# Router logits of the routed batches computed as column tiles in the attention output bank, then turned back

A Trainium2 kernel in Tile, reviewed for correctness before it was run.

## The reference

~~~python
import numpy as np
import jax
import jax.numpy as jnp
def _softmax(x, axis=-1):
    return jax.nn.softmax(x, axis=axis)
def _gelu(x):
    return jax.nn.gelu(x, approximate=True)
def _silu(x):
    return jax.nn.silu(x)
def _sigmoid(x):
    return jax.nn.sigmoid(x)
def _layernorm(x, axis=-1, eps=1e-05):
    m = jnp.mean(x, axis=axis, keepdims=True)
    v = jnp.var(x, axis=axis, keepdims=True)
    return (x - m) / jnp.sqrt(v + eps)
def _scatter_add(tgt, idx, src, axis=0):
    return tgt.at[idx].add(src)
def _segment_sum(src, seg, n):
    return jax.ops.segment_sum(src, seg, n)
kernel_name = 'mk_sandwich_d1_jaxref_r8_e8cfbd'
def setup_inputs(seed: int=0):
    np.random.seed(seed)
    _w = jnp.asarray
    def _L0_attn_setup():
        import jax, jax.numpy as jnp
        import numpy as np
        NUM_HEADS = 16
        key = jax.random.key(seed)
        ks = jax.random.split(key, 11)
        B, S, D = (4, 128, 128)
        M = 128
        hd = D // NUM_HEADS
        s = 0.02
        return {'x': jax.random.normal(ks[0], (B, S, D), jnp.float32), 'Wq': jax.random.normal(ks[1], (D, D), jnp.float32) * s, 'bq': jax.random.normal(ks[2], (D,), jnp.float32) * s, 'Wk': jax.random.normal(ks[3], (D, D), jnp.float32) * s, 'bk': jax.random.normal(ks[4], (D,), jnp.float32) * s, 'Wv': jax.random.normal(ks[5], (D, D), jnp.float32) * s, 'bv': jax.random.normal(ks[6], (D,), jnp.float32) * s, 'Wo': jax.random.normal(ks[7], (D, D), jnp.float32) * s, 'bo': jax.random.normal(ks[8], (D,), jnp.float32) * s, 'rel_k': jax.random.normal(ks[9], (2 * M + 1, hd), jnp.float32), 'rel_v': jax.random.normal(ks[10], (2 * M + 1, hd), jnp.float32)}
    _L0_attn_in = _L0_attn_setup()
    def _L0_ffn_setup():
        import jax, jax.numpy as jnp
        import numpy as np
        E = 16
        H = 128
        F = 256
        TOP_K = 1
        B, S = (2, 128)
        key = jax.random.key(seed)
        ks = jax.random.split(key, 7)
        s = 0.02
        return {'hidden_states': jax.random.normal(ks[0], (B, S, H), jnp.float32), 'w_router': jax.random.normal(ks[1], (E, H), jnp.float32) * s, 'gate_up_proj': jax.random.normal(ks[2], (E, H, 2 * F), jnp.float32) * s, 'down_proj': jax.random.normal(ks[3], (E, F, H), jnp.float32) * s, 'w_gate': jax.random.normal(ks[4], (F, H), jnp.float32) * s, 'w_up': jax.random.normal(ks[5], (F, H), jnp.float32) * s, 'w_down': jax.random.normal(ks[6], (H, F), jnp.float32) * s}
    _L0_ffn_in = _L0_ffn_setup()
    _d = {'L0_attn_x': _L0_attn_in['x'], 'L0_attn_Wq': _L0_attn_in['Wq'], 'L0_attn_bq': _L0_attn_in['bq'], 'L0_attn_Wk': _L0_attn_in['Wk'], 'L0_attn_bk': _L0_attn_in['bk'], 'L0_attn_Wv': _L0_attn_in['Wv'], 'L0_attn_bv': _L0_attn_in['bv'], 'L0_attn_Wo': _L0_attn_in['Wo'], 'L0_attn_bo': _L0_attn_in['bo'], 'L0_attn_rel_k': _L0_attn_in['rel_k'], 'L0_attn_rel_v': _L0_attn_in['rel_v'], 'L0_ffn_w_router': _L0_ffn_in['w_router'], 'L0_ffn_gate_up_proj': _L0_ffn_in['gate_up_proj'], 'L0_ffn_down_proj': _L0_ffn_in['down_proj'], 'L0_ffn_w_gate': _L0_ffn_in['w_gate'], 'L0_ffn_w_up': _L0_ffn_in['w_up'], 'L0_ffn_w_down': _L0_ffn_in['w_down']}
    _x0 = _d['L0_attn_x']
    _d['L0_attn_x'] = jax.random.normal(jax.random.fold_in(jax.random.key(seed), 1), (16, 512, 128), dtype=_x0.dtype)
    del _x0
    return _d
def reference(L0_attn_x, L0_attn_Wq, L0_attn_bq, L0_attn_Wk, L0_attn_bk, L0_attn_Wv, L0_attn_bv, L0_attn_Wo, L0_attn_bo, L0_attn_rel_k, L0_attn_rel_v, L0_ffn_w_router, L0_ffn_gate_up_proj, L0_ffn_down_proj, L0_ffn_w_gate, L0_ffn_w_up, L0_ffn_w_down):
    def _L0_attn_ref(x, Wq, bq, Wk, bk, Wv, bv, Wo, bo, rel_k, rel_v):
        import jax, jax.numpy as jnp
        import numpy as np
        NUM_HEADS = 16
        B, S, D = x.shape
        H = NUM_HEADS
        hd = D // H
        M = (rel_k.shape[0] - 1) // 2
        def proj(W, b):
            return (x @ W.T + b).reshape(B, S, H, hd).transpose(0, 2, 1, 3)
        q = proj(Wq, bq)
        k = proj(Wk, bk)
        v = proj(Wv, bv)
        r = jnp.arange(S)
        idx = jnp.clip(r[None, :] - r[:, None], -M, M) + M
        rpk = rel_k[idx]
        rpv = rel_v[idx]
        content = jnp.einsum('bhqd,bhkd->bhqk', q, k)
        relative = jnp.einsum('bhqd,qkd->bhqk', q, rpk)
        scores = (content + relative) / jnp.sqrt(jnp.float32(hd))
        w = jax.nn.softmax(scores, axis=-1)
        out = jnp.einsum('bhqk,bhkd->bhqd', w, v) + jnp.einsum('bhqk,qkd->bhqd', w, rpv)
        out = out.transpose(0, 2, 1, 3).reshape(B, S, D)
        return out @ Wo.T + bo
    def _L0_ffn_ref(hidden_states, w_router, gate_up_proj, down_proj, w_gate, w_up, w_down):
        import jax, jax.numpy as jnp
        import numpy as np
        E = 16
        H = 128
        F = 256
        TOP_K = 1
        B, S = (2, 128)
        b, s, h = hidden_states.shape
        x = hidden_states.reshape(-1, h)
        logits = x @ w_router.T
        _, top_idx = jax.lax.top_k(logits, TOP_K)
        mask = jax.nn.one_hot(top_idx, E, dtype=logits.dtype).sum(axis=1)
        scores = jax.nn.sigmoid(logits) * mask
        masked_inputs = scores.T[:, :, None] * x[None, :, :]
        gate_up = jnp.einsum('eth,ehf->etf', masked_inputs, gate_up_proj)
        gate, up = jnp.split(gate_up, 2, axis=-1)
        expert_out = jnp.einsum('etf,efh->eth', up * jax.nn.silu(gate), down_proj)
        shared = jax.nn.silu(x @ w_gate.T) * (x @ w_up.T) @ w_down.T
        out = shared + expert_out.sum(axis=0)
        return out.reshape(b, s, h)
    x = L0_attn_x
    x = x + _layernorm(_L0_attn_ref(_layernorm(x, axis=-1), L0_attn_Wq, L0_attn_bq, L0_attn_Wk, L0_attn_bk, L0_attn_Wv, L0_attn_bv, L0_attn_Wo, L0_attn_bo, L0_attn_rel_k, L0_attn_rel_v), axis=-1)
    x = x + _layernorm(_L0_ffn_ref(_layernorm(x, axis=-1), L0_ffn_w_router, L0_ffn_gate_up_proj, L0_ffn_down_proj, L0_ffn_w_gate, L0_ffn_w_up, L0_ffn_w_down), axis=-1)
    return x
_drawn_inputs = setup_inputs
def setup_inputs(seed=0):
    import zlib
    import numpy as np
    out = dict(_drawn_inputs(seed))
    spreads = {}
    factors = {'L0_attn_bq': 3.688, 'L0_attn_Wk': 4.338, 'L0_attn_bk': 8.0}
    for name, (base, spread) in spreads.items():
        noise = np.random.default_rng([zlib.crc32(name.encode()), seed]).standard_normal(out[name].shape)
        drawn = base * np.exp(spread * noise) if base else spread * noise
        out[name] = jnp.asarray(drawn.astype(out[name].dtype))
    for name, factor in factors.items():
        out[name] = (out[name] * factor).astype(out[name].dtype)
    return out
~~~

## The kernel before

This version passed the check below.

Parts that the change does not touch are left out, as marked.

~~~python
import math
from contextlib import ExitStack
import concourse.bass as bass
import concourse.tile as tile
from concourse import mybir
from concourse.masks import make_identity
from concourse._compat import with_exitstack
F32 = mybir.dt.float32
I32 = mybir.dt.int32
AF = mybir.ActivationFunctionType
ALU = mybir.AluOpType
AX = mybir.AxisListType
PSUM = bass.MemoryType.PSUM
DRAM = bass.MemoryType.DRAM
P = 128
S = 512
D = 128
H = 16
HD = 8
M = 128
NR = 2 * M + 1
NKT = S // P
HG = 4
HH = H // HG
TQ = 8
NC = P // 32
NE = 16
FF = 256
EPS = 1e-5
NBLK = 79
SURE = 73
PW = 133
FAR = 16384
class InOrder:
    def __init__(self, tc, engine):
        self.tc, self.engine = tc, engine
    def __getattr__(self, name):
        op = getattr(self.engine, name)
        return lambda *a, **k: self.tc.keep_in_program_order(op(*a, **k))
@with_exitstack
def relative_attention_then_moe(
    ctx: ExitStack,
    tc: tile.TileContext,
    x, WqT, bq, WkT, bk, WvT, bv, WoT, bo, rel_kT, rel_v,
    w_routerT, gate_up, down, w_gateT, w_upT, w_downT,
    out,
):
    nc = tc.nc
    B = x.shape[0]
    NT = B * NKT
    qscale = 1.0 / math.sqrt(HD)
    const = ctx.enter_context(tc.tile_pool(name="const", bufs=1))
    dram = ctx.enter_context(tc.tile_pool(name="dram", bufs=1, space=DRAM))
    ident = const.tile([P, P], F32, name="ident")
    make_identity(nc, ident)
    mhalf = const.tile([P, 16], F32, name="mhalf")
    nc.gpsimd.memset(mhalf, -0.5)
    x_sb, y_sb, mv_y = {}, {}, {}
    def rstd_of(pool, mv, n, tag, eng, root=nc.gpsimd):
        ve = pool.tile([P, n], F32, tag=f"{tag}_ve", name=f"{tag}_ve")
        eng.tensor_scalar_add(ve, mv[:, :, 1], EPS)
        rs = pool.tile([P, n], F32, tag=f"{tag}_rs", name=f"{tag}_rs")
        root.tensor_tensor(rs, ve, mhalf[:, 0:n], ALU.pow)
        return rs
    def stats(pool, mv, src, tag, eng):
        st = pool.tile([P, 6], F32, tag=f"{tag}_st", name=f"{tag}_st")
# ... lines 67 to 71 left out
    with ExitStack() as actx:
        wp = actx.enter_context(tc.tile_pool(name="attn_w", bufs=1))
        dp = actx.enter_context(tc.tile_pool(name="attn_dram", bufs=1, space=DRAM))
        bp = actx.enter_context(tc.tile_pool(name="attn_batch", bufs=2))
        up = actx.enter_context(tc.tile_pool(name="attn_unit", bufs=2))
        sp = actx.enter_context(tc.tile_pool(name="attn_small", bufs=4))
        ps_s = actx.enter_context(tc.tile_pool(name="ps_s", bufs=5, space=PSUM))
        ps_t = actx.enter_context(tc.tile_pool(name="ps_t", bufs=2, space=PSUM))
        ps_o = actx.enter_context(tc.tile_pool(name="ps_o", bufs=1, space=PSUM))
        pe, act, dve, sp_q, pool = (InOrder(tc, e) for e in (nc.tensor, nc.scalar, nc.vector, nc.sync, nc.gpsimd))
        def load_x(b):
            x_sb[b] = bp.tile([P, NKT, D], F32, tag="x", name=f"x_sb{b}", bufs=4)
            for n in range(NKT):
                sp_q.dma_start(
                    x_sb[b][n * 32 : (n + 1) * 32], x[b, n * P : (n + 1) * P].rearrange("(c q) d -> q c d", q=32)
                )
        load_x(0)
        wq = wp.tile([P, D], F32, name="wq")
        wk = wp.tile([P, D], F32, name="wk")
        wv = wp.tile([P, D], F32, name="wv")
        wo = wp.tile([P, D], F32, name="wo")
        bq_c = wp.tile([P, 1], F32, name="bq_c")
        bk_c = wp.tile([P, 1], F32, name="bk_c")
        bv_r = wp.tile([P, H, HD], F32, name="bv_r")
        bo_r = wp.tile([P, D], F32, name="bo_r")
        kend = wp.tile([P, 2], F32, name="kend")
        vend = wp.tile([P, 2, HD], F32, name="vend")
        LR = 511
        rext = wp.tile([HD, LR], F32, name="rext")
# ... lines 101 to 109 left out
        for i in range(2):
            sp_q.dma_start(
                kend[:, i : i + 1], bass.AP(rel_kT.tensor, rel_kT.offset + i * (NR - 1), [[0, H], [NR, HD], [1, 1]])
            )
        act.mul(bq_c, bq_c, qscale)
        bk_hi = wp.tile([P, 1], F32, name="bk_hi")
        relk = wp.tile([P, 504], F32, name="relk")
        kext = dp.tile([HD, LR], F32, name="kext")
        v_lo = wp.tile([P, H, HD], F32, name="v_lo")
        v_hi = wp.tile([P, H, HD], F32, name="v_hi")
        vext = dp.tile([LR, HD], F32, name="vext")
        relv = wp.tile([P, 384, HD], F32, name="relv")
        wo_h = wp.tile([P, D], F32, name="wo_h")
        def relative_keys():
            dve.tensor_copy(rext[:, 0:127], rext[:, 127:128].to_broadcast([HD, 127]))
            dve.tensor_copy(rext[:, 384:LR], rext[:, 383:384].to_broadcast([HD, LR - 384]))
            sp_q.dma_start(kext, rext)
            ka = kext[:, :]
            for e in range(2):
                sp_q.dma_start(
                    relk[e * 64 : (e + 1) * 64, :], bass.AP(ka.tensor, ka.offset, [[1, TQ], [LR, HD], [1, 504]])
                )
        def later_loads():
            sp_q.dma_start(vext[0:127, :], rel_v[0:1, :].to_broadcast([127, HD]))
            sp_q.dma_start(vext[127 : 127 + NR, :], rel_v)
            sp_q.dma_start(vext[384:LR, :], rel_v[NR - 1 : NR, :].to_broadcast([LR - 384, HD]))
            va = vext[:, :]
            sp_q.dma_start(
                relv.rearrange("p t d -> p (t d)"),
                bass.AP(va.tensor, va.offset, [[HD, P], [1, 384 * HD]]),
            )
            sp_q.dma_start(wo, WoT)
            wo_v = WoT.rearrange("(g h d) o -> h g d o", g=HG, h=HH)
            for h in range(HH):
                for g in range(HG):
                    r = h * 32 + g * HD
                    sp_q.dma_start(wo_h[r : r + HD, :], wo_v[h, g])
            sp_q.dma_start(bo_r, bo.partition_broadcast(P))
            sp_q.dma_start(wr, w_routerT)
        mh = wp.tile([P, H], F32, name="mh")
        nc.gpsimd.memset(mh, 1.0)
        nc.gpsimd.affine_select(mh, mh, [[-HD, H]], ALU.is_ge, 0.0, base=0, channel_multiplier=1)
        nc.gpsimd.affine_select(mh, mh, [[HD, H]], ALU.is_ge, 0.0, base=HD - 1, channel_multiplier=-1)
        mh4 = wp.tile([P, HH], F32, name="mh4")
        mi = wp.tile([P, 2, TQ], F32, name="mi")
        nc.gpsimd.memset(mi, 1.0)
        nc.gpsimd.affine_select(mi, mi, [[-64, 2], [HD, TQ]], ALU.is_ge, 0.0, base=-56, channel_multiplier=1)
        nc.gpsimd.affine_select(mi, mi, [[64, 2], [-HD, TQ]], ALU.is_ge, 0.0, base=56 + HD - 1, channel_multiplier=-1)
        mq = wp.tile([P, TQ], F32, name="mq")
        mz = wp.tile([P, 4], F32, name="mz")
        mz4 = wp.tile([P, HG, 4], F32, name="mz4")
        nc.gpsimd.memset(mz4, 1.0)
        nc.gpsimd.affine_select(mz4, mz4, [[-32, HG], [HD, 4]], ALU.is_ge, 0.0, base=-24, channel_multiplier=1)
        nc.gpsimd.affine_select(mz4, mz4, [[32, HG], [-HD, 4]], ALU.is_ge, 0.0, base=24 + HD - 1, channel_multiplier=-1)
        mj = wp.tile([P, 4, HG, HD], F32, name="mj")
        nc.gpsimd.memset(mj, 1.0)
        for sign in (1, -1):
            nc.gpsimd.affine_select(
                mj, mj, [[-sign * HD, 4], [-sign * 32, HG], [-sign, HD]], ALU.is_ge, 0.0, base=0, channel_multiplier=sign
            )
        msum = wp.tile([P, HG, HD], F32, name="msum")
        batch, wts = {}, {}
        def bank(shape, name):
            return ps_o.tile(shape, F32, tag="o", name=name)
        def x_stats(b, c):
            if c == 0:
                batch[b] = {"mv": sp.tile([P, NC, 2], F32, tag="mvx", name=f"mvx{b}")}
            stats(sp, batch[b]["mv"][:, c, :], x_sb[b][:, c, :], "lx", dve)
        def x_norm(b, eng=pool, between=None):
            mv = batch[b]["mv"]
            rs = rstd_of(sp, mv, NC, "lx", dve, pool)
            if between is not None:
                between()
            xn = bp.tile([P, NC, D], F32, tag="xn", name=f"xn{b}", bufs=1)
            for c in range(NC):
                eng.tensor_scalar(
                    xn[:, c, :], x_sb[b][:, c, :], mv[:, c, 0:1], rs[:, c : c + 1],
# ... lines 187 to 189 left out
        def x_turn(b):
            xn = batch[b]["xn"]
            pt = bank([P, S], f"ptx{b}")
            for c in range(NC):
                pe.transpose(pt[:, c * P : (c + 1) * P], xn[:, c, :], ident)
            xT = bp.tile([P, S], F32, tag="xT", name=f"xT{b}")
            batch[b]["xT"] = xT
            return lambda: act.copy(
                xT.rearrange("p (n c q) -> p c n q", n=NKT, c=NC), pt.rearrange("p (c n q) -> p c n q", n=NKT, c=NC)
            )
        def queries(b):
            xT = batch[b]["xT"]
            pq = bank([P, S], f"pq{b}")
            pe.matmul(
                pq.rearrange("p (c n q) -> p c n q", n=NKT, c=NC), wq,
                xT.rearrange("p (n c q) -> p c n q", n=NKT, c=NC), start=True, stop=True,
            )
            qp = bp.tile([P, TQ, S // TQ], F32, tag="qp", name=f"qp{b}")
            qz = bp.tile([P, 8, S // TQ], F32, tag="qz", name=f"qz{b}")
            batch[b].update(qp=qp, qz=qz)
            def leave():
# ... lines 211 to 214 left out
                qd = dp.tile([P, TQ, S // TQ], F32, tag="qd", name=f"qd{b}", bufs=2)
                sp_q.dma_start(qd, qp)
                batch[b]["qd"] = qd
                if b > 0:
                    queries_turned(b)
            return leave
        def queries_turned(b):
            qz, qd = batch[b]["qz"], batch[b]["qd"]
            for e in range(2):
                for i in range(TQ):
                    r = e * 64 + (7 - i) * HD
                    queue = act if b == 0 and i % 2 else sp_q
                    queue.dma_start(
                        qz[r : r + HD], qd[e * 64 : (e + 1) * 64, i, :].rearrange("(h d) t -> d h t", d=HD)
                    )
        def keys(b):
            pk = bank([P, S], f"pk{b}")
            pe.matmul(pk, wk, batch[b]["xT"], start=True, stop=True)
            kT = bp.tile([P, S], F32, tag="kT", name=f"kT{b}")
            batch[b]["kT"] = kT
            batch[b]["km"] = {}
            def leave():
# ... lines 237 to 240 left out
                act.activation(kT, pk, AF.Identity, bias=bk_c)
            return leave
        def near(c, n):
            q0 = n * P + c * 32
            return max(0, q0 - M), min(S, q0 + 32 + M)
        def mixed(b, n):
            batch[b]["km"][n] = bp.tile([P, S], F32, tag=f"km{n}", name=f"km{b}_{n}", bufs=1)
            return batch[b]["km"][n], near(0, n)[1]
        def keys_mixed(b, n):
            kT = batch[b]["kT"]
# ... lines 251 to 264 left out
        def values(b):
            xT = batch[b]["xT"]
            pv = bank([P, NKT, D], f"pv{b}")
            for t in range(NKT):
                pe.matmul(pv[:, t, :], xT[:, t * P : (t + 1) * P], wv, start=True, stop=True)
            v = bp.tile([P, 3, NKT, D], F32, tag="v", name=f"v{b}")
            batch[b]["v"] = v
            def leave():
                if b == 0:
                    for t, n in ((v_lo, 0), (v_hi, 1)):
                        dve.tensor_copy(t, vend[:, n : n + 1, :].to_broadcast([P, H, HD]))
                row = lambda t, n: t.rearrange("p h d -> p (h d)").unsqueeze(1).to_broadcast([P, n, D])
                dve.tensor_add(v[:, 0], pv, row(bv_r, NKT))
                pool.tensor_add(v[:, 1, 0:2], v[:, 0, 0:2], row(v_lo, 2))
                pool.tensor_add(v[:, 2, 2:4], v[:, 0, 2:4], row(v_hi, 2))
            return leave
        def expand(b, c):
            bt = batch[b]
            tt = slice(c * 16, (c + 1) * 16)
            qb = up.tile([P, 16, HH, TQ], F32, tag="qb", name=f"qb{b}_{c}")
# ... lines 285 to 289 left out
            qr = up.tile([P, 16, 8, TQ], F32, tag="qr", name=f"qr{b}_{c}")
# ... lines 291 to 296 left out
        ORDER = (0, 2, 1, 3)
        def scores(b, c, n):
            qb, qr = batch[b, c]
            km = batch[b]["km"][n]
            if n == 0:
                wts[b, c] = (
                    up.tile([P, NKT, HG, NKT, P], F32, tag="wT", name=f"wT{b}_{c}"),
                    sp.tile([P, NKT, HG], F32, tag="tot", name=f"tot{b}_{c}"),
# ... lines 305 to 307 left out
            ps = {g: ps_s.tile([P, S], F32, tag="s", name=f"ps{b}_{c}_{n}_{g}") for g in ORDER}
            for g in ORDER:
                r = slice(g * 32, (g + 1) * 32)
                pe.matmul(
                    ps[g], qb[r, n * 4 : (n + 1) * 4].rearrange("p t h q -> p (t h q)"), km[r], start=True, stop=False,
                )
            for wave in (ORDER[:2], ORDER[2:]):
                for t in range(4):
                    m0 = lo - q0 - t * TQ + 248
                    for g in wave:
                        r = slice(g // 2 * 64, g // 2 * 64 + 64)
                        h = slice(g % 2 * HH, g % 2 * HH + HH)
                        pe.matmul(
                            ps[g][t * 32 : (t + 1) * 32, lo:hi],
                            qr[r, n * 4 + t, h].rearrange("p h q -> p (h q)"),
                            relk[r, m0 : m0 + hi - lo], start=False, stop=True,
                        )
            wts[b, c, n] = ps
        def peak(b, c, n, g):
            nmax = sp.tile([P, 1], F32, tag="nmax", name=f"nmax{b}_{c}_{n}_{g}", bufs=8)
            dve.tensor_reduce(nmax, wts[b, c, n][g], AX.X, ALU.max, negate=True)
            wts[b, c, n, g] = nmax
        def exps(b, c, n, g):
            w = up.tile([P, S], F32, tag="w", name=f"w{b}_{c}_{n}_{g}", bufs=8)
# ... lines 332 to 335 left out
        def turn(b, c, n, g):
            w = wts.pop((b, c, n, g))
            pt = ps_t.tile([P, NKT, P], F32, tag="t", name=f"pt{b}_{c}_{n}_{g}")
            for kt in range(NKT):
                pe.transpose(pt[:, (kt - n) % NKT, :], w[:, kt * P : (kt + 1) * P], ident)
            return wts[b, c][0][:, n, g], pt
        def sums(b, c):
            rt = sp.tile([P, NKT, HG], F32, tag="rt", name=f"rt{b}_{c}")
            dve.reciprocal(rt, wts[b, c][1])
            rb = up.tile([P, NKT, HG, 32], F32, tag="rb", name=f"rb{b}_{c}", bufs=1)
            pool.tensor_copy(rb, rt.unsqueeze(3).to_broadcast([P, NKT, HG, 32]))
            batch[b, c, "rb"] = rb
        def sums_turn(b, c):
            rb = batch.pop((b, c, "rb"))
            pr = bank([P, NKT, P], f"prt{b}_{c}")
            for n in range(NKT):
                pe.transpose(pr[:, n, :], rb[:, n].rearrange("p g i -> p (g i)"), ident)
            R = up.tile([P, NKT * 4, HH, 2, 4], F32, tag="R", name=f"R{b}_{c}", bufs=1)
            Rz = up.tile([P, NKT * 4, HH, 2, 4], F32, tag="Rz", name=f"Rz{b}_{c}")
            Rh = up.tile([P, NKT * 4, HH, TQ], F32, tag="Rh", name=f"Rh{b}_{c}")
            batch[b, c, "R"] = (Rh, Rz)
            def leave():
# ... lines 358 to 365 left out
                )
            return leave
        def join_places(pj, b, c):
            oz = batch.pop((b, c, "oz"))
            for h in range(HH):
                pe.matmul(
                    pj[h * 32 : (h + 1) * 32, :], msum.rearrange("p g d -> p (g d)"),
                    oz[:, h].rearrange("p n t q -> p (n t q)"), start=True, stop=True,
                )
            oj = up.tile([P, P], F32, tag="oj", name=f"oj{b}_{c}")
            batch[b, c, "oj"] = oj
            return lambda: dve.tensor_copy(oj, pj)
        def attend(b, c, n, done=None):
            wT = wts[b, c][0]
            v = batch[b]["v"]
            Rh = batch[b, c, "R"][0]
            if n == 0:
                batch[b, c, "oT"] = up.tile([P, NKT * 4, TQ], F32, tag="oT", name=f"oT{b}_{c}")
            oT = batch[b, c, "oT"]
            every3 = bank([P, 3, P], f"pa{b}_{c}_{n}")
            pa = every3[:, 0]
            for kt in range(NKT):
                vn = 1 if kt <= n - 2 else 2 if kt >= n + 2 else 0
                for g in range(HG):
                    r = slice(g * 32, (g + 1) * 32)
                    pe.matmul(
                        pa[r, :], v[:, vn, kt, r], wT[:, n, g, (kt - n) % NKT, :],
                        start=(kt == 0), stop=(kt == NKT - 1),
                    )
            t = slice(n * 4, n * 4 + 4)
            summed = join_places(every3[:, 1], *done) if done is not None else lambda: None
            near_done = attend_near(every3[:, 2], b, c, n)
            def leave():
                od = up.tile([P, 4, HH, TQ], F32, tag="od", name=f"od{b}_{c}_{n}")
                dve.tensor_mul(od, pa.rearrange("p (t h q) -> p t h q", h=HH, q=TQ), Rh[:, t])
                near_done()
                summed()
                dve.tensor_reduce(oT[:, t], od.rearrange("p t h q -> p t q h"), AX.X, ALU.add)
            return leave
        def attend_near(pn, b, c, n):
            wT = wts[b, c][0]
            if n == 0:
                batch[b, c, "oz"] = up.tile([P, HH, NKT, 4, TQ], F32, tag="oz", name=f"oz{b}_{c}")
            oz = batch[b, c, "oz"]
            pz = pn.rearrange("p (n h f q) -> p n h f q", n=NKT, h=HH, f=2)
            for f in range(2):
                for k, n0, n1 in ((0, 0, 4), (3, 1, 4), (1, 0, 3)):
                    a = (P if k == 1 else -P if k == 3 else 0) - c * 32 - (2 * n + f) * 4 + 252
                    for g in range(HG):
                        r = slice(g * 32, (g + 1) * 32)
                        pe.matmul(
                            pz[r, n0:n1, :, f, :],
                            relv[:, a : a + 4, :].rearrange("p t d -> p (t d)"),
# ... lines 419 to 424 left out
            if n == NKT - 1:
                wts.pop((b, c))
                batch.pop((b, c, "R"))
            def leave():
                dve.tensor_mul(
                    oz[:, :, :, n, :].rearrange("p h n q -> p n h q"),
                    pn.rearrange("p (n h q) -> p n h q", n=NKT, h=HH),
                    Rz.rearrange("p (n t) h f q -> p n t h (f q)", t=4)[:, :, n],
                )
            return leave
        def output(b, c):
            oT, oj = batch.pop((b, c, "oT")), batch.pop((b, c, "oj"))
            if c == 0:
                y_sb[b] = bp.tile([P, NC, D], F32, tag="y", name=f"y_sb{b}")
                mv_y[b] = bp.tile([P, NC, 2], F32, tag="mv_y", name=f"mv_y{b}")
            py = bank([P, D], f"py{b}_{c}")
            pe.matmul(py, oT.rearrange("p t q -> p (t q)"), wo, start=True, stop=False)
            pe.matmul(py, oj, wo_h, start=False, stop=True)
            def leave():
                dve.tensor_add(y_sb[b][:, c, :], py, bo_r)
                stats(sp, mv_y[b][:, c, :], y_sb[b][:, c, :], "ly", dve)
            return leave
        wr = wp.tile([P, NE], F32, name="wr")
        order = wp.tile([P, NE], F32, name="order")
        nc.gpsimd.iota(order, [[-1, NE]], base=NE, channel_multiplier=0, allow_small_or_imprecise_dtypes=True)
        ids = wp.tile([P, NT], I32, name="ids")
        for n in range(NKT):
            nc.gpsimd.iota(
                ids[n * 32 : (n + 1) * 32, :].rearrange("p (b c) -> p b c", c=NC), [[-S, B], [-32, NC]],
                base=FAR - n * P, channel_multiplier=-1,
            )
        before = wp.tile([P, P], F32, name="before")
        nc.gpsimd.memset(before, 1.0)
        nc.gpsimd.affine_select(before, before, [[1, P]], ALU.is_ge, 0.0, base=-1, channel_multiplier=-1)
        every = wp.tile([P, P], F32, name="every")
        nc.gpsimd.memset(every, 1.0)
        ones_e = wp.tile([P, NE], F32, name="ones_e")
        nc.gpsimd.memset(ones_e, 1.0)
        carry = {}
        blocks = const.tile([P, 1], I32, name="blocks")
        rows = dram.tile([NBLK * P, PW], F32, name="rows")
        zero = wp.tile([P, PW], F32, name="zero")
        nc.gpsimd.memset(zero, 0.0)
        def clear_rows(n0, n1):
            sp_q.dma_start(
                rows.rearrange("(n p) w -> p n w", p=P)[:, n0:n1, :],
                zero.unsqueeze(1).to_broadcast([P, n1 - n0, PW]),
            )
        for nm in ("cnt", "nb", "shift"):
            t0 = wp.tile([P, NE], F32, name=f"{nm}_0")
            nc.gpsimd.memset(t0, 0.0)
            carry[nm] = t0
        opened = wp.tile([P, 1], F32, name="opened_0")
        nc.gpsimd.memset(opened, 0.0)
        carry["opened"] = opened
        def route(b, c0=0, c1=NC):
            eng = dve if b == B - 1 else pool
            nc_, pieces, nm = c1 - c0, slice(c0, c1), f"{b}_{c0}"
            y = y_sb[b][:, pieces, :]
            mvy = mv_y[b][:, pieces, :]
            last = b == B - 1 and c1 == NC
            rs = rstd_of(sp, mvy, nc_, "ry", dve, pool)
            if b == B - 1:
                yield
            pay = bp.tile([P, nc_, PW], F32, tag="pay", name=f"pay{nm}")
            pint = pay.bitcast(I32)
            mv = sp.tile([P, nc_, 2], F32, tag="mv1", name=f"mv1_{nm}")
# ... lines 492 to 495 left out
            eng.tensor_add(pay[:, :, 0:D], x_sb[b][:, pieces, :], y)
            pool.tensor_copy(pint[:, :, D + 4 : D + 5], ids[:, b * NC + c0 : b * NC + c1].unsqueeze(2))
            yield
            for t in range(0, nc_, 2):
                stats(sp, mv[:, t, :], pay[:, t, 0:D], "l1", dve)
            yield
            for t in range(1, nc_, 2):
                stats(sp, mv[:, t, :], pay[:, t, 0:D], "l1", dve)
            yield
            rs1 = rstd_of(sp, mv, nc_, "l1", dve, pool)
            if b == B - 1:
                yield
            x2 = bp.tile([P, nc_, D], F32, tag="x2", name=f"x2_{nm}", bufs=1)
            for t in range(nc_):
# ... lines 510 to 515 left out
            pool.tensor_copy(pay[:, :, D + 1 : D + 2], rs1.unsqueeze(2))
            yield
            x2T = bp.tile([P, nc_ * P], F32, tag="x2T", name=f"x2T{nm}", bufs=1)
            def turn_x2():
                pt = bank([P, nc_ * P], f"ptf{nm}")
                for t in range(nc_):
                    pe.transpose(pt[:, t * P : (t + 1) * P], x2[:, t, :], ident)
                return lambda: act.copy(x2T, pt)
            yield turn_x2
            lg = sp.tile([P, nc_, NE], F32, tag="lg", name=f"lg{nm}")
            def logits():
                pl = bank([P, nc_, NE], f"pl{nm}")
                for t in range(nc_):
                    pe.matmul(pl[:, t, :], x2T[:, t * P : (t + 1) * P], wr, start=True, stop=True)
                return lambda: dve.tensor_copy(lg, pl)
            yield logits
            shape = [P, nc_, NE]
            mx = sp.tile([P, nc_], F32, tag="mx", name=f"mx{nm}")
            dve.tensor_reduce(mx, lg, AX.X, ALU.max)
            sg = sp.tile([P, nc_], F32, tag="sg", name=f"sg{nm}")
            act.activation(sg, mx, AF.Exp, scale=-1.0)
            oh = sp.tile(shape, F32, tag="oh", name=f"oh{nm}")
            dve.tensor_tensor(oh, lg, mx.unsqueeze(2).to_broadcast(shape), ALU.is_equal)
            dve.tensor_mul(oh, oh, order.unsqueeze(1).to_broadcast(shape))
            yield
            km = sp.tile([P, nc_], F32, tag="km", name=f"km{nm}")
            dve.tensor_reduce(km, oh, AX.X, ALU.max)
            dve.tensor_tensor(oh, oh, km.unsqueeze(2).to_broadcast(shape), ALU.is_equal)
            dve.tensor_scalar(pint[:, :, D + 3], km, -1.0, float(NE), ALU.mult, ALU.add)
            dve.tensor_scalar_add(sg, sg, 1.0)
            dve.reciprocal(pay[:, :, D + 2], sg)
            yield
            place = sp.tile(shape, F32, tag="place", name=f"place{nm}")
            state = {}
            def places():
                pr = bank([P, 2, nc_, NE], f"pr_{nm}")
                flat = oh.rearrange("p t e -> p (t e)")
                pe.matmul(pr[:, 0].rearrange("p t e -> p (t e)"), before, flat, start=True, stop=True)
                pe.matmul(pr[:, 1].rearrange("p t e -> p (t e)"), every, flat, start=True, stop=True)
                def leave():
                    cnt = carry["cnt"]
                    for t in range(nc_):
                        dve.tensor_add(place[:, t, :], pr[:, 0, t, :], cnt)
                        nxt = sp.tile([P, NE], F32, tag="cnt", name=f"cnt{b}_{c0 + t}")
                        dve.tensor_add(nxt, pr[:, 1, t, :], cnt)
                        cnt = nxt
                    state["cnt"] = cnt
                return leave
            yield places
            cnt = state["cnt"]
            nb = sp.tile([P, NE], F32, tag="nb", name=f"nb{nm}")
            dve.tensor_scalar(nb, cnt, 1.0 / P, 127.0 / 256.0, ALU.mult, ALU.add)
            dve.tensor_scalar(nb, nb, 8388608.0, -8388608.0, ALU.add, ALU.add)
            fresh = sp.tile([P, NE], F32, tag="fresh", name=f"fresh{nm}")
            dve.tensor_sub(fresh, nb, carry["nb"])
            upto = sp.tile([P, NE], F32, tag="upto", name=f"upto{nm}")
            dve.tensor_tensor_scan(upto, ones_e, fresh, carry["opened"], ALU.mult, ALU.add)
            ahead = sp.tile([P, NE], F32, tag="ahead", name=f"ahead{nm}")
            dve.tensor_sub(ahead, upto, nb)
            dve.scalar_tensor_tensor(ahead, ahead, float(P), carry["shift"], ALU.mult, ALU.subtract)
            yield
            full = sp.tile([P, NE], F32, tag="full", name=f"full{nm}")
            dve.tensor_scalar_mul(full, carry["nb"], float(P))
            beyond = sp.tile(shape, F32, tag="beyond", name=f"beyond{nm}")
            row = lambda a: a.unsqueeze(1).to_broadcast(shape)
            dve.tensor_tensor(beyond, place, row(full), ALU.is_ge)
            dve.tensor_mul(beyond, beyond, row(ahead))
            dve.tensor_add(place, place, row(carry["shift"]))
            dve.tensor_add(place, place, beyond)
            yield
            dve.tensor_mul(place, place, oh)
            at_f = sp.tile([P, nc_], F32, tag="at_f", name=f"at_f{nm}")
            dve.tensor_reduce(at_f, place, AX.X, ALU.add)
            at_i = sp.tile([P, nc_], I32, tag="at_i", name=f"at_i{nm}")
            dve.tensor_copy(at_i, at_f)
            shift = sp.tile([P, NE], F32, tag="shift", name=f"shift{nm}")
            dve.scalar_tensor_tensor(shift, fresh, 0.5, ahead, ALU.is_ge, ALU.mult)
            dve.tensor_add(shift, shift, carry["shift"])
            opened = sp.tile([P, 1], F32, tag="opened", name=f"opened{nm}")
            dve.tensor_copy(opened, upto[:, NE - 1 : NE])
            carry.update(cnt=cnt, nb=nb, shift=shift, opened=opened)
            if last:
                dve.tensor_copy(blocks, opened)
            for t in range(nc_):
                if not last:
                    yield
                own_rows("rows", pool.indirect_dma_start(
                    rows[:, :], bass.IndirectOffsetOnAxis(ap=at_i[:, t : t + 1], axis=0), pay[:, t, :], None
                ))
        at = lambda i: (i // 16, i % 16 // NKT, i % NKT)
        total = B * 16
        for c in range(NC):
            x_stats(0, c)
        x_norm(0, dve, relative_keys)
# ... lines 610 to 625 left out
        for i in range(total + 24):
            b, c, n = at(i)
            k = i % 16
            last = i - 1 if 0 <= i - 1 < total else None
            old = i - 5 if 0 <= i - 5 < total else None
            live = i < total
            done = at(i - 9)[:2] if n == 1 and 0 <= i - 9 < total else None
            nxt = b + 1 if b + 1 < B else None
            spare = None
            if 0 < b < B and k == 6:
                routes[b - 1, 0] = route(b - 1)
            if i == total + 1:
                routes[b - 1, 0] = route(b - 1, 0, NC - 1)
            if i == total + 5:
                routes[b - 1, 1] = route(b - 1, NC - 1, NC)
            if n == 0 and 0 <= i - 4 < total:
                sums(*at(i - 4)[:2])
                spare = lambda: sums_turn(*at(i - 4)[:2])
            if n == 1 and i >= 9 and i - 9 < total:
                spare = lambda: output(*at(i - 9)[:2])
            if 10 <= i < 30:
                clear_rows((i - 10) * NBLK // 20, (i - 9) * NBLK // 20)
            if nxt is not None:
                if k == 0 and b + 2 < B:
                    load_x(b + 2)
                if k in (6, 7, 14, 15):
                    f = {6: x_turn, 7: queries, 14: keys, 15: values}[k]
                    spare = lambda: f(nxt)
            if live:
                scores(b, c, n)
            if last is not None:
                T = {g: turn(*at(last), g) for g in ORDER[:2]}
            if live:
                for g in ORDER[:2]:
                    peak(b, c, n, g)
                    exps(b, c, n, g)
            if last is not None:
                dve.tensor_copy(*T[ORDER[0]])
                act.copy(*T[ORDER[1]])
            if live:
                for g in ORDER[2:]:
                    peak(b, c, n, g)
                    exps(b, c, n, g)
            if old is not None:
                attend(*at(old), done=done)()
            elif done is not None:
                join_places(bank([P, P], f"pj{b}"), *done)()
            if last is not None:
                T = {g: turn(*at(last), g) for g in ORDER[2:]}
            if spare is not None:
                leave = spare()
            if last is not None:
                dve.tensor_copy(*T[ORDER[2]])
                act.copy(*T[ORDER[3]])
            if spare is not None:
                leave()
            if nxt is not None and k in (0, 2):
                x_stats(nxt, k)
                x_stats(nxt, k + 1)
                if k == 2:
                    x_norm(nxt)
            if last is not None and at(last)[1] < NC - 1:
                keys_advance(*at(last))
            if nxt is not None:
                for n1 in {14: (0,), 15: (1, 2)}.get(k, ()):
                    keys_mixed(nxt, n1)
            if k == 0 and 0 < b < B:
                keys_mixed(b, 3)
            for r in sorted(routes):
                if r[0] < B - 2:
                    turns = i - (r[0] + 1) * 16 - 6 in (0, 1, 2, 3, 4, 5, 6, 7, 12, 13, 14, 15, 16, 17, 19, 20, 21)
                else:
                    turns = {7: 2, 9: 0, 12: 0, 13: 2, 15: 2}.get(k, 1) if live else 1
                for _ in range(turns):
# ... lines 700 to 707 left out
        act.activation(sp.tile([P, 16], F32, name="half"), mhalf, AF.Sigmoid)
    with ExitStack() as fctx:
        wp = fctx.enter_context(tc.tile_pool(name="ffn_w", bufs=1))
        xp = fctx.enter_context(tc.tile_pool(name="ffn_x", bufs=1))
        ep = fctx.enter_context(tc.tile_pool(name="ffn_e", bufs=6))
        fp = fctx.enter_context(tc.tile_pool(name="ffn", bufs=4))
        sp = fctx.enter_context(tc.tile_pool(name="ffn_small", bufs=4))
        ps_g = fctx.enter_context(tc.tile_pool(name="ps_g", bufs=2, space=PSUM))
        ps_x = fctx.enter_context(tc.tile_pool(name="ps_x", bufs=1, space=PSUM))
        ps_f = fctx.enter_context(tc.tile_pool(name="ps_f", bufs=3, space=PSUM))
        pe, act, dve, pool = (InOrder(tc, e) for e in (nc.tensor, nc.scalar, nc.vector, nc.gpsimd))
        wgu = wp.tile([P, 2 * FF], F32, name="wgu")
        wd = wp.tile([P, 2, D], F32, name="wd")
# ... lines 721 to 727 left out
        def fetch_rows(c):
            n0, n1 = starts[c], starts[c + 1]
            xc = xp.tile([P, n1 - n0, PW], F32, name=f"xc{c}")
            st["fetched"] = nc.sync.dma_start(xc, rows_v[:, n0:n1, :]).ins
            to = xp.tile([P, n1 - n0], I32, name=f"to{c}")
# ... lines 733 to 742 left out
        def fetch(i):
# ... lines 744 to 750 left out
            gu = ep.tile([P, 2 * FF], F32, tag="gu", name=f"gu{i}")
            nc.sync.dma_start(gu.unsqueeze(1), gate_up_v[:, bass.ds(e, 1), :])
            dn = ep.tile([P, 2, D], F32, tag="dn", name=f"dn{i}")
# ... lines 754 to 756 left out
        def norm(i):
            x = st[i]["x"]
            x2 = fp.tile([P, 2, D], F32, tag="x2", name=f"x2b{i}")
# ... lines 760 to 762 left out
        def turn_in(i):
            pt = ps_x.tile([P, 2, P], F32, tag="x", name=f"ptb{i}")
            for k in range(2):
                pe.transpose(pt[:, k, :], st[i]["x2"][:, k, :], ident)
            xT = fp.tile([P, 2, P], F32, tag="xT", name=f"xTb{i}")
            act.copy(xT, pt)
            st[i]["xT"] = xT
        def gates(i):
            xT = st[i]["xT"]
            pg = ps_g.tile([P, 2, 2, 2, P], F32, tag="g", name=f"pg{i}")
# ... lines 773 to 777 left out
            g = fp.tile([P, 2, 2, P], F32, tag="g", name=f"g{i}")
            act.activation(g, pg[:, 0], AF.Sigmoid)
            st[i].update(pg=pg, g=g)
        def product(i):
            pg, g = st[i]["pg"], st[i]["g"]
            dve.tensor_mul(g, g, pg[:, 0])
            h = fp.tile([P, 2, 2, P], F32, tag="h", name=f"h{i}")
            dve.tensor_mul(h, g, pg[:, 1])
            st[i]["h"] = h
        def down_proj(i):
            s = st[i]
            h = s["h"]
            po = ps_f.tile([P, D], F32, tag="f", name=f"po{i}")
# ... lines 791 to 793 left out
            mv = sp.tile([P, 1, 2], F32, tag="mvf", name=f"mvf{i}")
# ... lines 795 to 797 left out
            mr = sp.tile([P, 1], F32, tag="mr", name=f"mr{i}")
            pool.tensor_mul(mr, mv[:, :, 0], rs)
            s.update(rs=rs, mr=mr)
        def residual(i):
            s = st[i]
            xb = fp.tile([P, D], F32, tag="xb", name=f"xb{i}")
            act.activation(xb, s["x"][:, 0:D], AF.Identity, bias=s["mr"], scale=-1.0)
            s["xb"] = xb
        def leave(i):
            s = st.pop(i)
            f = fp.tile([P, D], F32, tag="f", name=f"f{i}")
# ... lines 809 to 843 left out
_T = ["L0_attn_Wq", "L0_attn_Wk", "L0_attn_Wv", "L0_attn_Wo", "L0_attn_rel_k",
      "L0_ffn_w_router", "L0_ffn_w_gate", "L0_ffn_w_up", "L0_ffn_w_down"]
_INS = ["L0_attn_x", "L0_attn_Wq", "L0_attn_bq", "L0_attn_Wk", "L0_attn_bk", "L0_attn_Wv", "L0_attn_bv",
        "L0_attn_Wo", "L0_attn_bo", "L0_attn_rel_k", "L0_attn_rel_v", "L0_ffn_w_router",
        "L0_ffn_gate_up_proj", "L0_ffn_down_proj", "L0_ffn_w_gate", "L0_ffn_w_up", "L0_ffn_w_down"]
def kernel(**inputs):
# ... lines 850 to 856 left out
    for name in _INS:
# ... lines 858 to 860 left out
        args.append(nc.dram_tensor(f"in_{name}_dram", a.shape, _mybir.dt.from_np(a.dtype), kind="ExternalInput").ap())
    shape = inputs["L0_attn_x"].shape
    args.append(nc.dram_tensor("out_0_dram", shape, _mybir.dt.float32, kind="ExternalOutput").ap())
# ... lines 864 to 868 left out
~~~

## The change

For batches before the last two, the router logits no longer take four token-major matmuls. The router weight is padded with zeros to 32 columns, so that four column-tile matmuls produce logits with experts on partitions. They ride in the middle third of an attention output bank, the place that `join_places` uses only when n is 1. One transpose then restores the token-major layout for the unchanged routing steps, and the last two batches keep the direct path.

~~~diff
--- before.py
+++ after.py
@@ -144,9 +144,9 @@
                 for g in range(HG):
                     r = h * 32 + g * HD
                     sp_q.dma_start(wo_h[r : r + HD, :], wo_v[h, g])
             sp_q.dma_start(bo_r, bo.partition_broadcast(P))
-            sp_q.dma_start(wr, w_routerT)
+            sp_q.dma_start(wr[:, 0:NE], w_routerT)
         mh = wp.tile([P, H], F32, name="mh")
         nc.gpsimd.memset(mh, 1.0)
         nc.gpsimd.affine_select(mh, mh, [[-HD, H]], ALU.is_ge, 0.0, base=0, channel_multiplier=1)
         nc.gpsimd.affine_select(mh, mh, [[HD, H]], ALU.is_ge, 0.0, base=HD - 1, channel_multiplier=-1)
@@ -168,8 +168,9 @@
                 mj, mj, [[-sign * HD, 4], [-sign * 32, HG], [-sign, HD]], ALU.is_ge, 0.0, base=0, channel_multiplier=sign
             )
         msum = wp.tile([P, HG, HD], F32, name="msum")
         batch, wts = {}, {}
+        riders = []
         def bank(shape, name):
             return ps_o.tile(shape, F32, tag="o", name=name)
         def x_stats(b, c):
             if c == 0:
@@ -392,9 +393,13 @@
                         pa[r, :], v[:, vn, kt, r], wT[:, n, g, (kt - n) % NKT, :],
                         start=(kt == 0), stop=(kt == NKT - 1),
                     )
             t = slice(n * 4, n * 4 + 4)
-            summed = join_places(every3[:, 1], *done) if done is not None else lambda: None
+            summed = lambda: None
+            if done is not None:
+                summed = join_places(every3[:, 1], *done)
+            elif riders:
+                summed = riders.pop()(every3[:, 1])
             near_done = attend_near(every3[:, 2], b, c, n)
             def leave():
                 od = up.tile([P, 4, HH, TQ], F32, tag="od", name=f"od{b}_{c}_{n}")
                 dve.tensor_mul(od, pa.rearrange("p (t h q) -> p t h q", h=HH, q=TQ), Rh[:, t])
@@ -443,9 +448,10 @@
             def leave():
                 dve.tensor_add(y_sb[b][:, c, :], py, bo_r)
                 stats(sp, mv_y[b][:, c, :], y_sb[b][:, c, :], "ly", dve)
             return leave
-        wr = wp.tile([P, NE], F32, name="wr")
+        wr = wp.tile([P, 32], F32, name="wr")
+        nc.gpsimd.memset(wr, 0.0)
         order = wp.tile([P, NE], F32, name="order")
         nc.gpsimd.iota(order, [[-1, NE]], base=NE, channel_multiplier=0, allow_small_or_imprecise_dtypes=True)
         ids = wp.tile([P, NT], I32, name="ids")
         for n in range(NKT):
@@ -525,11 +531,26 @@
             lg = sp.tile([P, nc_, NE], F32, tag="lg", name=f"lg{nm}")
             def logits():
                 pl = bank([P, nc_, NE], f"pl{nm}")
                 for t in range(nc_):
-                    pe.matmul(pl[:, t, :], x2T[:, t * P : (t + 1) * P], wr, start=True, stop=True)
+                    pe.matmul(pl[:, t, :], x2T[:, t * P : (t + 1) * P], wr[:, 0:NE], start=True, stop=True)
                 return lambda: dve.tensor_copy(lg, pl)
-            yield logits
+            def logits_tiles(pn):
+                for t in range(NC):
+                    pe.matmul(
+                        pn[t * 32 : (t + 1) * 32, :], wr, x2T[:, t * P : (t + 1) * P], start=True, stop=True
+                    )
+                return lambda: dve.tensor_copy(lgT, pn)
+            def turn_logits():
+                pl = bank([P, NC, 32], f"pl{nm}")
+                pe.transpose(pl.rearrange("p c e -> p (c e)"), lgT, ident)
+                return lambda: dve.tensor_copy(lg, pl[:, :, 0:NE])
+            if b < B - 2:
+                lgT = bp.tile([P, P], F32, tag="lgT", name=f"lgT{nm}", bufs=1)
+                riders.append(logits_tiles)
+                yield turn_logits
+            else:
+                yield logits
             shape = [P, nc_, NE]
             mx = sp.tile([P, nc_], F32, tag="mx", name=f"mx{nm}")
             dve.tensor_reduce(mx, lg, AX.X, ALU.max)
             sg = sp.tile([P, nc_], F32, tag="sg", name=f"sg{nm}")
~~~

## The check

The check is the build for the chip, then a run in the instruction-level simulator with its race detector on. The run must end, and the outputs must be finite and agree with the reference within bounds. The ways it can end:

A. it passes
B. a data race: two accesses to the same memory (SBUF, PSUM or DRAM) that nothing orders, a PSUM bank conflict among them
C. a semaphore race: a wait that different increments can meet, or an increment or clear that is not ordered with a wait and can change what the wait sees
D. deadlock or hang: instructions wait on each other for ever, whether the build finds the cycle, the simulator stops, or the run times out
E. NaN or inf turns up in an output or on the way
F. wrong values: finite, but they differ from the reference by more than the check allows
G. a read of memory that was never written or still holds another tile's data, or an access out of bounds
H. the build refuses the kernel: no space, an operand or instruction that the hardware rules do not allow, or a check of the builder such as low-precision accumulation
I. the chip stops the program with an error

## The review, before the run

**Order of the new logits steps (highest risk).** `lgT` has one writer, `dve.tensor_copy(lgT, pn)`, which is the leave of `logits_tiles`. It is emitted only when a later `attend` executes `summed = riders.pop()(every3[:, 1])`. Its reader is `pe.transpose(pl.rearrange("p c e -> p (c e)"), lgT, ident)` in `turn_logits`.

The generator runs `riders.append(logits_tiles)` and `yield turn_logits` within one resume, with no plain `yield` between them. Routes are resumed at the end of an iteration, after that iteration's `attend`, so no `attend` can fall between the append and the yielded step.

The driver body is not shown, so what it does with a yielded callable must be inferred:
- `yield places` is followed at once by `cnt = state["cnt"]`, which its leave sets. The callable and its leave therefore run before the next resume.
- No visible loop line picks up a postponed route step.
- `ps_o` has `bufs=1`, and PE and DVE are `InOrder`. A leave held past the next `attend` would deadlock, so step and leave must run together.
- The turn offsets put `turn_x2` at k=10, `logits` at k=11 and `places` at k=2 of the next batch. These are iterations with no `spare` using the bank, which fits immediate execution.

With immediate execution, route 0 is created at i=22. Its resumes at i=22 to 25 reach the four plain yields, assuming the omitted lines hold no further yield. `turn_x2` runs at i=26. At i=27 the rider is appended and `turn_logits` runs in the same turn.

The rider cannot be popped before the `attend` of i=28, where n=0 and `done` is None. The transpose is thus traced before any write of `lgT`. Dependencies follow program order, so the read gets no producer and the later copy is ordered after it as write-after-read. The first `lgT` slot has never been written. For later routes, the slot holds the previous batch's tile.

A plain `yield` after the append would repair this. The visible yields make 16 resumes and the offset tuple has 17 entries, so it would fit. A driver that held each callable until the following turn would also make the code correct; that is the main route to a pass.

**Rider in the attention bank.** `pa` finishes its four `kt` passes before the rider's `start=True` matmuls. The Trainium skill's PSUM page says such a start clears written-bits over the bank and touched quadrants but leaves the data, so `pa` survives. `attend_near` follows it, as it followed `join_places` before. Safe.

**Shapes.** `wr` [128,32] against 128 token columns gives 32×128 per quadrant. The transpose yields `pl[q, c, e]`, and `pl[:, :, 0:NE]` matches `lg` [P,4,16]. NC equals `nc_` on this path. Safe.

**Padding.** `nc.gpsimd.memset(wr, 0.0)` is traced before `later_loads()` can run, since that function needs `wr` bound. The DMA into `wr[:, 0:NE]` is therefore a tracked overwrite, and columns 16–31 stay zero. Safe.

**Rider selection.** `elif riders` skips n=1, where `done` owns the region. Closures hold their own generator's `x2T` and `lgT`. `x2T` is not rewritten until the next batch's k=10. Safe.

**Space.** The additions are 512 B for `lgT` and 64 B for `wr` per partition. Summing the visible tiles leaves a few KiB below the usable limit. Probably safe.

**Numerics.** The contraction still runs over the same 128 channels, and the fp32 turn through the identity only moves values. No concern.

**Least trusted place:** `riders.append(logits_tiles)` directly before `yield turn_logits`. The likely first symptom is a read of unwritten `lgT`. It could also surface as NaN, or as a slot deadlock because the tile's first write comes after its read.

Chances: A 20%, B 2%, C 1%, D 13%, E 11%, F 4%, G 43%, H 5%, I 1%.

Forecast: G.

## The result

The version produced NaN or inf.

~~~text
NonfiniteError: pl0_0_3549 has 8192 nan elements, 100%
~~~

## The repair

A later version passed the same check. Against the failing version:

~~~diff
--- before.py
+++ after.py
@@ -516,43 +516,44 @@
                 eng.tensor_scalar(
                     x2[:, t, :], pay[:, t, 0:D], mv[:, t, 0:1], rs1[:, t : t + 1], ALU.subtract, ALU.mult
                 )
             dve.scalar_tensor_tensor(
                 pay[:, :, D : D + 1], mv[:, :, 0:1], -1.0, rs1.unsqueeze(2), ALU.mult, ALU.mult
             )
             pool.tensor_copy(pay[:, :, D + 1 : D + 2], rs1.unsqueeze(2))
             yield
             x2T = bp.tile([P, nc_ * P], F32, tag="x2T", name=f"x2T{nm}", bufs=1)
+            lgT = bp.tile([P, P], F32, tag="lgT", name=f"lgT{nm}", bufs=1) if b < B - 2 else None
+            def logits_tiles(pn):
+                for t in range(NC):
+                    pe.matmul(
+                        pn[t * 32 : (t + 1) * 32, :], wr, x2T[:, t * P : (t + 1) * P], start=True, stop=True
+                    )
+                return lambda: dve.tensor_copy(lgT, pn)
             def turn_x2():
+                if b < B - 2:
+                    riders.append(logits_tiles)
                 pt = bank([P, nc_ * P], f"ptf{nm}")
                 for t in range(nc_):
                     pe.transpose(pt[:, t * P : (t + 1) * P], x2[:, t, :], ident)
                 return lambda: act.copy(x2T, pt)
             yield turn_x2
             lg = sp.tile([P, nc_, NE], F32, tag="lg", name=f"lg{nm}")
             def logits():
                 pl = bank([P, nc_, NE], f"pl{nm}")
                 for t in range(nc_):
                     pe.matmul(pl[:, t, :], x2T[:, t * P : (t + 1) * P], wr[:, 0:NE], start=True, stop=True)
                 return lambda: dve.tensor_copy(lg, pl)
-            def logits_tiles(pn):
-                for t in range(NC):
-                    pe.matmul(
-                        pn[t * 32 : (t + 1) * 32, :], wr, x2T[:, t * P : (t + 1) * P], start=True, stop=True
-                    )
-                return lambda: dve.tensor_copy(lgT, pn)
             def turn_logits():
                 pl = bank([P, NC, 32], f"pl{nm}")
                 pe.transpose(pl.rearrange("p c e -> p (c e)"), lgT, ident)
                 return lambda: dve.tensor_copy(lg, pl[:, :, 0:NE])
             if b < B - 2:
-                lgT = bp.tile([P, P], F32, tag="lgT", name=f"lgT{nm}", bufs=1)
-                riders.append(logits_tiles)
                 yield turn_logits
             else:
                 yield logits
             shape = [P, nc_, NE]
             mx = sp.tile([P, nc_], F32, tag="mx", name=f"mx{nm}")
             dve.tensor_reduce(mx, lg, AX.X, ALU.max)
             sg = sp.tile([P, nc_], F32, tag="sg", name=f"sg{nm}")
             act.activation(sg, mx, AF.Exp, scale=-1.0)
             oh = sp.tile(shape, F32, tag="oh", name=f"oh{nm}")
~~~

## Which parts matter

Each of these was run through the same check:

- only the part of the repair at lines 525 to 526 (from `def turn_x2():`) of the failing version: passed the check

## Why

**The fault.** `lgT` is read before anything has written it. These two lines run in one resume of the `route` generator:

`riders.append(logits_tiles)`
`yield turn_logits`

The only writer of `lgT` is `dve.tensor_copy(lgT, pn)`. It is emitted when a later `attend` reaches `summed = riders.pop()(every3[:, 1])` and then calls `summed()`. The reader is `pe.transpose(pl.rearrange("p c e -> p (c e)"), lgT, ident)`.

**Order for the first batch.** `routes[b - 1, 0] = route(b - 1)` is created at i=22 for batch 0, and the turn tuple gives one resume at each of i=22 to 29. Four plain yields take i=22 to 25, if left-out lines 492 to 495 hold no yield. `turn_x2` comes at i=26, and `turn_logits` at i=27.

In the loop body `attend` stands above the route turns, so the `attend` of i=27 has already run when the rider is appended. The first pop is in the `attend` of i=28, where the loop's n is 0 and `done` is None. The transpose is therefore traced first. No earlier write exists for it to wait on, and the copy can only be ordered after it.

**The message.** The simulator fills memory never written with NaN. The transpose took that NaN from `lgT` into `pl`. The name `pl0_0` is batch 0 with `c0` 0, the first route.

The whole `pl` tile has 128·4·32 = 16384 elements, while `pl[:, :, 0:NE]` has 128·4·16 = 8192. The reported count therefore fits the operand of `dve.tensor_copy(lg, pl[:, :, 0:NE])`. The transpose's own read of `lgT` raised nothing.

**The repair.** It defines `lgT` and `logits_tiles` before `turn_x2`, and puts `riders.append(logits_tiles)` inside `turn_x2`. The rider now waits from i=26. At i=27 the loop's n is 3, so `done` is None and that iteration's `attend` pops the rider. The copy into `lgT` is then traced before the transpose of the same iteration. `act.copy(x2T, pt)` has been traced one iteration earlier, so the rider's operand is ready too. This cures the order; it does not merely silence the check.

**The run of a part.** The part at lines 525 to 526 passed alone. It must include the early definitions as well as the append. With the append alone, `turn_x2` would name a `logits_tiles` that is bound only on a later resume.

The other part of the repair deletes the old definition, the old `lgT` tile and the old append. The check did not need it. It is more than tidying, though. Without it a second `lgT` tile and a second rider remain, and `turn_logits` reads the second tile.

A likely reason that this still passed is that `tag="lgT"` with `bufs=1` gives both tiles one slot, which the first rider had filled with the same batch's logits. That is an inference, and the run does not show why the read was not refused. The full repair should be kept.

**Not settled.** The driver lines that call the yielded steps are left out. The failure and the passing part both fit immediate execution.

## On a chip

Yes, it would do harm: the transpose waits for no producer, so it would take whatever the `lgT` slot holds, which for later batches is the previous batch's logits, and those values choose the experts. This rests on the code; no run on a chip is shown.

## The review in hindsight

The review named the cause, down to `riders.append(logits_tiles)` directly before `yield turn_logits`, and worked out i=27 for the read and i=28 for the first pop. Comparing the route turn with the `attend` earlier in the same iteration was the step that decided it.

It chose another letter, G. The step that went wrong is "The likely first symptom is a read of unwritten `lgT`." It assumed that the read itself would be stopped. The review had already written "The first `lgT` slot has never been written." Such memory holds NaN in the simulator. For batch 0 the transpose's own read of `lgT` raised nothing, so the NaN passed through the transpose and was caught in `pl`.

The slot deadlock it allowed for did not occur. Its suggested repair, a plain `yield` after the append, was not run.

## What to carry to other kernels

When work is handed to a queue that another part of the loop drains, compare the place of the drain in the loop body with the place of the consumer. The producer must be emitted before the consumer, since dependencies that follow program order cannot reach forward to a later write. To forecast the symptom when the reader is a TensorE transpose, ask whether the slot was ever written: here memory never written went through a TensorE transpose as NaN and was reported on the transpose's PSUM output.
